# A change to a kernel

A Trainium2 kernel in raw Bass. Each change is traced through the code before it is run; then its result is given, and at the end why.

## The inputs

From the reference program:

~~~python
kernel_name = 'mk_decoder_preln_d1_seqx_r4_7512d7'
~~~

The reference program's inputs, by name, type and shape:

~~~text
x: float32 [1, 2048, 256]
ctx_1024: float32 [1, 1601, 256]
L0_attn_W1_q: float32 [64, 512]
L0_attn_W2_q: float32 [64, 512]
L0_attn_W1_k: float32 [64, 256]
L0_attn_W2_k: float32 [64, 256]
L0_attn_Wv: float32 [256, 256]
L0_attn_bv: float32 [256]
L0_attn_Wo: float32 [256, 256]
L0_attn_bo: float32 [256]
L0_xattn_Wq: float32 [256, 256]
L0_xattn_Wk: float32 [256, 256]
L0_xattn_Wv: float32 [256, 256]
L0_xattn_Wo: float32 [256, 256]
L0_xattn_bo: float32 [256]
L0_ffn_gate_query: float32 [16, 256]
L0_ffn_log_temp: float32 []
L0_ffn_w1: float32 [16, 256, 1024]
L0_ffn_b1: float32 [16, 1024]
L0_ffn_w2: float32 [16, 1024, 256]
L0_ffn_b2: float32 [16, 256]
~~~

## The kernel

This version passes the check below. Parts that the changes do not touch are left out, as marked.

~~~python
from contextlib import ExitStack
import concourse.bass as bass
import numpy as np
from concourse import mybir
F32 = mybir.dt.float32
BF16 = mybir.dt.bfloat16
U32 = mybir.dt.uint32
I32 = mybir.dt.int32
ALU = mybir.AluOpType
ACT = mybir.ActivationFunctionType
AX_X = mybir.AxisListType.X
P = 128
T = 2048
D = 256
DK = D // P
S = 1601
H = 16
DH = D // H
VW = DH + 1
VB = H * VW + (32 - VW)
VP = 288
NC = 6
TB = T // P
TILE = 512
NT = T // TILE
BPT = TILE // P
SB = -(-S // P)
SP = 1604
ST = -(-S // TILE)
E = 16
CAP = 64
FF = 1024
NSLOT = 8
NCH = P // E
CHUNK = T // NCH
NBIAS = 3
EPS = 1e-5
SINK_ITERS = 6
LSCALE = 6.0 ** -0.5
BF16_ONES = float(np.array([0x3F803F80], np.uint32).view(np.float32)[0])
Q_PAIRS = [(0, 1), (0, 2), (0, 3), (1, 2), (1, 3), (2, 3)]
K_PAIRS = [(2, 3), (3, 1), (1, 2), (0, 3), (2, 0), (0, 1)]
Q_SLOTS = (0, 1, 0, 1, 2, 0)
K_SLOTS = (0, 0, 1, 1, 0, 2)
NS = len(Q_SLOTS)
def weave(steps, fill):
    out, done = [], 0
    for i, s in enumerate(steps):
        upto = len(fill) * (i + 1) // len(steps)
        out += [s] + fill[done:upto]
        done = upto
    return [s for s in out if s[0] != "gap"]
def build_plan():
    quads, w = [], [0]
    def attend(kind, j):
        out = []
        for g in range(4):
            blocks = BPT * (j + 1) if kind == "self" else SB
            for i in range(blocks):
                n = len(quads)
                quads.append((kind, j, g, i, i == blocks - 1))
                out += [[("scores", n, 0)], [("scores", n, 1)]]
                if n:
                    k, jj, gg, _, end = quads[n - 1]
                    out.append([("pv", n - 1)] + ([("o_evac", k, jj, gg, n - 1)] if end else []))
        return out
    def load_x(kind, j):
        use = []
        for b in range(BPT * j, BPT * j + BPT):
            use.append((b, w[0]))
            w[0] += 1
        return use
    def norm_steps(use, kind):
        s = [("x_load", kind, b, u) for b, u in use]
        s += [("stats", kind, b, u) for b, u in use]
        return s
    def prep(j):
        use = load_x("prep", j)
        s = norm_steps(use, "prep") + [("carry", j)]
        for n, (b, u) in enumerate(use):
            s += [("norm", "prep", b, u), ("x_turn", "prep", b, u)]
            if n:
                s += [("project", use[n - 1][0])]
        s += [("project", use[-1][0]), ("carry_out", j)]
        turns = [("lines", j)] + [("gap",)] * 10
        for b, _ in use:
            turns += [("line_turn", b), ("gap",)]
        return s, turns + [("line_load", j)]
    def join(kind, j):
        use = load_x(kind, j)
        s = [("x_load", kind, b, u) for b, u in use]
        for n in range(len(use) + (4 if kind == "cross" else 1)):
            if 0 <= n - 1 < len(use):
                s += [("a_turn", kind, *use[n - 1])]
            if n < len(use):
                s += [("o_turn", kind, *use[n])]
            if 0 <= n - 1 < len(use):
                s += [("out_proj", kind, *use[n - 1])]
            if kind == "cross" and 0 <= n - 2 < len(use):
                s += [("norm", "cross", *use[n - 2]), ("x_turn", "cross", *use[n - 2])]
            if kind == "cross" and 0 <= n - 3 < len(use):
                s += [("gate", use[n - 3][0])]
        return s
    def query(j):
        use = load_x("query", j)
        head = norm_steps(use, "query") + [("gap",)]
        for b, u in use:
            head += [("norm", "query", b, u), ("x_turn", "query", b, u)]
        head += [("x_query", j, m) for m in range(DK)]
        body = []
        for b, _ in use:
            m = [("max", j, b, h, c) for h in range(H) for c in range(ST)]
            if b > BPT * j:
                m[4:4] = [("shift", j, b - 1)]
                m[12:12] = [("shift_turn", j, b - 1)]
            body += m
        b = BPT * j + BPT - 1
        end = [("shift", j, b), ("gap",), ("gap",), ("shift_turn", j, b), ("shift_load", j)] + [("gap",)] * 10
        return head, body, end
    ctx = []
    for t in range(ST):
        ctx += [("ctx_k", t, 0), ("ctx_k", t, 1)]
        ctx += [("ctx_v", b) for b in range(BPT * t, min(BPT * t + BPT, SB), 2)]
        ctx += [("ctx_load", t)]
    p0, turns = prep(0)
    at = p0.index(("carry", 0))
    third = len(ctx) // 3
    plan = p0[:at] + weave(p0[at:], ctx[:third])
    def run(steps, fill):
        for s in weave([("quad", s) for s in steps], fill):
            if s[0] == "quad":
                plan.extend(s[1])
            else:
                plan.append(s)
    def mix(head, steps, fill):
        n = min(len(fill), len(steps))
        out = []
        for a, z in zip(steps[:n], fill[:n]):
            out += [a, z]
        return head + out + steps[n:] + fill[n:]
    def behind_lines(turns, head):
        return turns[:1] + head[:BPT] + turns[1:] + head[BPT:]
    def late(steps, head):
        at = len(steps) - 3 * len(head)
        out = steps[:at]
        for i, h in enumerate(head):
            out += [h] + steps[at + 3 * i:at + 3 * i + 3]
        return out
    p1, turns1 = prep(1)
    plan += turns[:1] + p1[:BPT] + weave(turns[11:], ctx[third:2 * third])
    plan += weave(p1[BPT:], ctx[2 * third:])
    p2, turns2 = prep(2)
    run(attend("self", 0), behind_lines(turns1, p2))
    sa1, sa2, sa3 = (attend("self", j) for j in (1, 2, 3))
    run(sa1[:21], [("gap",)] * 2 + join("self", 0))
    p3, turns3 = prep(3)
    run(sa1[21:], behind_lines(turns2, p3))
    run(sa2[:33], [("gap",)] * 2 + join("self", 1))
    head, body, end = query(0)
    fill = behind_lines(turns3, head) + [("query_load", 0)] + [("gap",)] * 16
    early = (len(body) + 3 * len(fill)) // 6
    run(sa2[33:], fill + body[:early])
    jn = [("gap",)] * 4 + join("self", 2)
    later = body[early + 40:] + end
    run(sa3[:45], mix([], jn, body[early:early + 40]))
    head, body, next_end = query(1)
    run(sa3[45:], late(later, head))
    for j in range(NT - 1):
        xa = attend("cross", j)
        jn = join("self", 3) if j == 0 else join("cross", j - 1)
        fill = mix(jn[:BPT] + [("query_load", j + 1), ("gap",), ("gap",)], jn[BPT:], [("gap",)] * 8 + body)
        fill += next_end
        if j == 0:
            for e in range(3):
                fill.insert(len(fill) // 2 + 30 * e, ("weights", e))
        if j + 2 < NT:
            head, body, next_end = query(j + 2)
            fill = late(fill, head)
        run(xa, fill)
    xa = attend("cross", NT - 1)
    run(xa[:36], [("gap",)] * 4 + join("cross", NT - 2))
    jn = join("cross", NT - 1)
    run(xa[36:], jn[:BPT])
    jn = jn[BPT:]
    plan += [("pv", len(quads) - 1), ("o_evac", "cross", NT - 1, 3, len(quads) - 1)]
    plan += jn
    g_use = {}
    G_STEPS = ("ctx_k", "ctx_v", "x_turn", "project", "line_turn", "o_turn", "a_turn", "out_proj", "x_query", "max",
               "shift_turn", "gate")
    for s in plan:
        if s[0] in G_STEPS:
            assert s not in g_use
            g_use[s] = len(g_use)
    return plan, quads, g_use
def decoder_layer(nc, x, ctx_t, w_self, w_o, w_xq, w_xk, w_xv, w_xo, bv, bo, xbo, gate_t, log_temp, w1, b1, w2, b2, out):
    PLAN, QUADS, G_USE = build_plan()
    n_plan = len(PLAN)
    where = {s: n for n, s in enumerate(PLAN)}
    line_d = nc.dram_tensor("line_d", (2, 3, H * NC, T), BF16, kind="Internal").ap()
    xk_d = nc.dram_tensor("xk_d", (3, D, SP), BF16, kind="Internal").ap()
    xq_d = nc.dram_tensor("xq_d", (3, D, T), BF16, kind="Internal").ap()
    shift_d = nc.dram_tensor("shift_d", (3, H, T), BF16, kind="Internal").ap()
    x1_d = nc.dram_tensor("x1_d", (T, D), F32, kind="Internal").ap()
    xn_d = nc.dram_tensor("xn_d", (T, D), F32, kind="Internal").ap()
    affin_d = nc.dram_tensor("affin_d", (T, E), F32, kind="Internal").ap()
    ctx = ExitStack()
    with ctx:
        def sb(name, shape, dt=F32):
            return ctx.enter_context(nc.sbuf_tensor(name, shape, dt))
        def sem(name):
            return ctx.enter_context(nc.semaphore(name))
        self_region = sb("self_region", [P, 16896])
        k_line = self_region[:, 0:8192].bitcast(BF16).rearrange("p (a t) -> p a t", a=8)
        v_self = self_region[:, 8192:8192 + TB * VP].rearrange("p (b v) -> p b v", b=TB)
        q_line = [self_region[:, 12800 + 2048 * r:14848 + 2048 * r].bitcast(BF16).rearrange("p (a t) -> p a t", a=8)
                  for r in range(2)]
        cross_region = sb("cross_region", [P, H * SP // 2 + SB * VP])
        k_cross = cross_region[:, 0:H * SP // 2].bitcast(BF16).rearrange("p (h s) -> p h s", h=H)
        v_cross = cross_region[:, H * SP // 2:].rearrange("p (b v) -> p b v", b=SB)
        probs = sb("probs", [P, 4, 2, TILE])
        probs_flat = probs[:, :, :, :].rearrange("p a b c -> p (a b c)")
        ctx_sb = probs_flat[:, 0:DK * S].rearrange("p (k s) -> p k s", k=DK)
        even_region = sb("even_region", [P, 4096])
        raw = even_region[:, 0:1024].rearrange("p (b n) -> p b n", b=BPT)
        lines = even_region[:, 1024:1792].rearrange("p (s h c) -> p s h c", s=8, h=H)
        lines_t = even_region[:, 1792:2560].rearrange("p (s h c) -> p s h c", s=8, h=H)
        line_parts = even_region[:, 2560:3712].bitcast(BF16).rearrange("p (s q n) -> p s q n", s=8, q=3)
        line_n2 = even_region[:, 3712:3840]
        line_rn = even_region[:, 3840:3968]
        q_cross = [even_region[:, 0:4096].bitcast(BF16).rearrange("p (h t) -> p h t", h=H),
                   self_region[:, 0:4096].bitcast(BF16).rearrange("p (h t) -> p h t", h=H)]
        slots = [self_region[:, 4096 * (s + 1):4096 * (s + 2)] for s in range(3)]
        slots += [cross_region[:, 4096 * s:4096 * (s + 1)] for s in range(4)]
        slots += [probs_flat]
        o_region = sb("o_region", [P, 4 * TILE])
        o_sb = o_region[:, :].rearrange("p (g t) -> p g t", g=4)
        wxk_sb = o_region[:, 0:512].rearrange("p (k n) -> p k n", k=DK)
        wxv_sb = o_region[:, 512:1024].rearrange("p (k n) -> p k n", k=DK)
        xn_t = sb("xn_t", [P, DK, TILE + 1])
        carry = sb("carry", [P, DK])
        xb = sb("xb", [P, 4, D])
        xn = sb("xn", [P, 2, D])
        bn = sb("bn", [P, 4, 6])
        mv = sb("mv", [P, 4, 2])
        rstd = sb("rstd", [P, 4])
        attn = sb("attn", [P, D])
        rsum = sb("rsum", [P, H])
        attn_t = sb("attn_t", [P, DK, P])
        late_region = sb("late_region", [P, 384])
        line_t = late_region[0:H * NC, :].bitcast(BF16).rearrange("p (a t) -> p a t", a=6)
        wself_sb = sb("wself_sb", [P, DK, 640])
        parts_a = sb("parts_a", [P, 3, TILE], BF16)
        rest = sb("rest", [P, TILE])
        shift_parts = sb("shift_parts", [P, 3, H], BF16)
        shift_t = sb("shift_t", [3 * H, TILE], BF16)
        shift_f = sb("shift_f", [P, 2, H])
        mx = sb("mx", [P, 2, H, ST])
        wo_sb = sb("wo_sb", [P, DK, D])
        wxq_sb = sb("wxq_sb", [P, DK, D])
        wxo_sb = sb("wxo_sb", [P, DK, D])
        gate_sb = sb("gate_sb", [P, DK, E])
        bv_sb = sb("bv_sb", [P, D])
        bo_sb = sb("bo_sb", [P, D])
        xbo_sb = sb("xbo_sb", [P, D])
        ident = sb("ident", [P, P])
        identb = sb("identb", [P, P], BF16)
        half = sb("half", [P, 1])
        parts_ctx = [parts_a[:, :, :],
                     probs_flat[:, 3328:4096].bitcast(BF16).rearrange("p (q t) -> p q t", q=3)]
        parts_q = [parts_a[:, :, :],
                   wself_sb[:, :, :].rearrange("p k n -> p (k n)")[:, 0:768].bitcast(BF16)
                   .rearrange("p (q t) -> p q t", q=3)]
        logits = sb("logits", [P, TB, E])
        wself_flat = wself_sb[:, :, :].rearrange("p k n -> p (k n)")
        sink = wself_flat[:, 768:1024].rearrange("p (b e) -> p b e", b=TB)
        turned = wself_flat[0:E, 1024:1280].rearrange("p (a n) -> p a n", a=2)
        ones = late_region[:, 0:P]
        tmp16 = late_region[:, P:P + 4 * E].rearrange("p (a e) -> p a e", a=4)
        temp = sb("temp", [P, 2])
        affin = logits
        affin_r = sink.rearrange("p b e -> p (b e)")
        chunk_v = o_region[:, 0:CHUNK]
        best_v = o_region[:, CHUNK:CHUNK + CAP]
        best_i = o_region[:, CHUNK + CAP:CHUNK + 2 * CAP].bitcast(U32)
        best_f = o_region[:, CHUNK + 2 * CAP:CHUNK + 3 * CAP]
        cand_v = o_region[0:E, 512:512 + NCH * CAP]
        cand_i = o_region[0:E, 1024:1024 + NCH * CAP]
        tops = shift_t[0:E, :].bitcast(F32)[:, 0:3 * CAP].rearrange("p (a n) -> p a n", a=3)
        chunk_steps = late_region[:, P + 4 * E:P + 4 * E + NCH]
# ... lines 290 to 302 left out
        ps = [ctx.enter_context(nc.psum_tensor(f"scores{r}", [P, 2, TILE], F32)) for r in range(2)]
        po = ctx.enter_context(nc.psum_tensor("po", [P, TILE], F32))
        pg = [ctx.enter_context(nc.psum_tensor(f"g{r}", [P, TILE], F32)) for r in range(3)]
        s_w = {n: sem(f"w_{n}") for n in ("ctx", "xk", "xv", "self", "rest")}
        const_ready = sem("const_ready")
        v_ones = sem("v_ones")
        k_ones = sem("k_ones")
        g_full = sem("g_full")
        g_free = sem("g_free")
        dve_step = sem("dve_step")
        scores_full = sem("scores_full")
        exp_done = sem("exp_done")
        mask_done = sem("mask_done")
# ... lines 316 to 318 left out
        x_biased = sem("x_biased")
        x_stored = [sem(f"x_stored{r}") for r in range(4)]
        var_ready = sem("var_ready")
        rstd_ready = sem("rstd_ready")
# ... lines 323 to 328 left out
        parts_stored = [sem(f"parts_stored{r}") for r in range(2)]
        ctx_loaded = sem("ctx_loaded")
# ... lines 331 to 349 left out
        def g_at(step):
            return G_USE[step]
# ... lines 352 to 355 left out
        def count_before(test, step):
            return sum(1 for s in PLAN[:where[step]] if test(s))
        splits = [s for s in PLAN if s[0] in ("ctx_k", "x_query")]
        norms = [s for s in PLAN if s[0] == "norm"]
        stats = [(s[1], s[2], s[3]) for s in PLAN if s[0] == "stats" or (s[0] == "out_proj" and s[1] == "cross")]
        joins = [s for s in PLAN if s[0] == "out_proj"]
        biased = [s for s in PLAN if s[0] == "x_load" and s[1] in ("self", "cross")]
# ... lines 363 to 367 left out
        mask_no = {n: m for m, n in enumerate(masks)}
        last_quad = {}
        for n, (kind, j, g, i, end) in enumerate(QUADS):
# ... lines 371 to 374 left out
        def quad_cols(n):
            kind, j, g, i, _ = QUADS[n]
            off = max(0, i - BPT * j) * P if kind == "self" else 0
            rows = min(P, S - i * P) if kind == "cross" else P
            return off, rows
        ctx_splits = sum(1 for s in splits if s[0] == "ctx_k")
        ctx_parts = [-(-ctx_splits // 2), ctx_splits // 2]
        ctx_users = [g_at(s) for s in PLAN if s[0] in ("ctx_k", "ctx_v")]
        NG = len(G_USE)
# ... lines 384 to 389 left out
        TG = {s: NG + n for n, s in enumerate(tail)}
        def tail_full(dve, name):
            dve.wait_ge(g_full, TG[name] + 1)
            return pg[TG[name] % 3]
        def tail_bank(pe, name):
            pe.wait_ge(g_free, TG[name] - 2)
            return pg[TG[name] % 3]
        def load_w1(eng, e):
            s = e % NSLOT
            eng.dma_start(slots[s][:, 0:2048].rearrange("p (k n) -> p k n", k=2),
                          w1[e].rearrange("(k p) n -> p k n", p=P)).then_inc(w1_loaded[s], 16)
        def load_w2(eng, e):
            s = e % NSLOT
            eng.dma_start(slots[s][:, 2048:4096].rearrange("p (k n) -> p k n", k=8),
                          w2[e].rearrange("(k p) n -> p k n", p=P)).then_inc(w2_loaded[s], 16)
        def load_line_side(eng, j, side):
            cols = slice(j * TILE, (j + 1) * TILE)
            slots_of, dst = ((Q_SLOTS, q_line[j % 2]), (K_SLOTS, k_line[:, :, cols]))[side]
            for s, part in enumerate(slots_of):
                src = line_d[side, part, :, cols].rearrange("(a e c) t -> c e a t", e=2, c=NC)
                for e in range(2):
                    eng.dma_start(dst[64 * e + s * NC:64 * e + (s + 1) * NC, :, :],
                                  src[:, e, :, :]).then_inc(lines_loaded[j], 16)
        block = ctx.enter_context(nc.Block())
        @block.sync
        def _(sp):
# ... lines 416 to 436 left out
            for step in PLAN:
                kind = step[0]
                if kind == "x_load":
                    plain_load(step)
                elif kind == "stats" and step[3] == 0:
                    sp.dma_start(ctx_sb, ctx_t.rearrange("(k p) s -> p k s", p=P)).then_inc(s_w["ctx"], 16)
                    sp.dma_start(wxk_sb, w_xk.rearrange("(k p) n -> p k n", p=P)).then_inc(s_w["xk"], 16)
                    sp.dma_start(wxv_sb, w_xv.rearrange("(k p) n -> p k n", p=P)).then_inc(s_w["xv"], 16)
                    for dst, src in ((wo_sb, w_o), (wxq_sb, w_xq), (wxo_sb, w_xo)):
                        sp.dma_start(dst[:, :, :], src.rearrange("(k p) n -> p k n", p=P)).then_inc(s_w["rest"], 16)
# ... lines 447 to 450 left out
                elif kind in ("ctx_k", "x_query"):
                    n = splits.index(step)
                    r = n % 2
                    sp.wait_ge(parts_ready, n + 1)
                    if kind == "ctx_k":
                        _, t, m = step
                        n_keys = min(TILE, S - t * TILE)
                        dst = xk_d[:, m * P:(m + 1) * P, t * TILE:t * TILE + n_keys]
                        src = parts_ctx[r][:, :, 0:n_keys]
                    else:
                        _, j, m = step
                        dst = xq_d[:, m * P:(m + 1) * P, j * TILE:(j + 1) * TILE]
                        src = parts_q[r]
                    sp.dma_start(dst.rearrange("q p n -> p q n"), src).then_inc(parts_stored[r], 16)
                    n_parts[r] += 1
                elif kind == "ctx_load":
                    t = step[1]
                    n_keys = min(TILE, S - t * TILE)
                    for r in range(2):
                        sp.wait_ge(parts_stored[r], 16 * n_parts[r])
                    for s, part in enumerate(K_SLOTS):
                        sp.dma_start(k_cross[s * DH:(s + 1) * DH, :, t * TILE:t * TILE + n_keys],
                                     xk_d[part, :, t * TILE:t * TILE + n_keys].rearrange("(h d) n -> d h n", d=DH)
                                     ).then_inc(ctx_loaded, 16)
                elif kind == "query_load":
                    j = step[1]
                    for r in range(2):
                        sp.wait_ge(parts_stored[r], 16 * n_parts[r])
                    if j == 1:
                        sp.wait_ge(pv_done, last_quad["self", NT - 1] + 1)
                    if j >= 2:
                        sp.wait_ge(pv_done, last_quad["cross", j - 2] + 1)
                    for s, part in enumerate(Q_SLOTS):
                        sp.dma_start(q_cross[j % 2][s * DH:(s + 1) * DH, :, :],
                                     xq_d[part, :, j * TILE:(j + 1) * TILE].rearrange("(h d) n -> d h n", d=DH)
                                     ).then_inc(query_loaded[j], 16)
                elif kind == "line_turn":
# ... lines 488 to 492 left out
                elif kind == "line_load":
# ... lines 494 to 498 left out
                    if j:
                        load_line_side(sp, j, 1)
                elif kind == "out_proj":
                    _, which, b, u = step
                    r = u % 4
# ... lines 504 to 533 left out
            def load_biases(i):
                for e in range(2):
                    rows = slice(CAP * e, CAP * (e + 1))
                    for dst, src in ((b1_sb, b1), (b2_sb, b2)):
                        sp.dma_start(dst[i % NBIAS][rows, :], src[2 * i + e].partition_broadcast(CAP)
                                     ).then_inc(bias_loaded[i % NBIAS], 16)
# ... lines 540 to 544 left out
            def next_w1(i):
                sp.wait_ge(g_full, TG["h", i, 1] + 1)
                for e in range(2 * i + NSLOT, 2 * i + 2 + NSLOT):
                    load_w1(sp, e)
# ... lines 549 to 556 left out
                    for e in range(2 * i + NSLOT, 2 * i + 2 + NSLOT):
                        load_w2(sp, e)
        @block.gpsimd
        def _(pool):
            pool.memset(half[:, :], -0.5).then_inc(const_ready, 1)
            pool.memset(ident[:, :], 0.0).then_inc(const_ready, 1)
            pool.memset(identb[:, :], 0.0).then_inc(const_ready, 1)
            pool.wait_ge(const_ready, 3)
            for m in (ident, identb):
                pool.affine_select(out=m[:, :], in_=m[:, :], compare_op=ALU.not_equal, fill=1.0, base=0,
                                   pattern=[[-1, P]], channel_multiplier=1).then_inc(const_ready, 1)
            pool.wait_ge(const_ready, 5)
            pool.memset(cross_region[NS * DH:P, 0:H * SP // 2], BF16_ONES).then_inc(k_ones, 1)
            pool.wait_ge(k_ones, 1)
            for step in PLAN:
                kind = step[0]
                if kind == "stats" or (kind == "out_proj" and step[1] == "cross"):
                    u = step[3]
                    pool.wait_ge(var_ready, stat_no[u] + 1)
                    pool.tensor_tensor(rstd[:, u % 4:u % 4 + 1], mv[:, u % 4, 1:2], half[:, 0:1],
                                       ALU.pow).then_inc(rstd_ready, 1)
                elif kind == "x_load" and step[1] in ("self", "cross"):
                    u = step[3]
                    if u == biased[0][3]:
                        pool.wait_ge(s_w["rest"], 128)
                    pool.wait_ge(x_loaded[u % 4], 16 * (u // 4 + 1))
                    pool.tensor_tensor(xb[:, u % 4, :], xb[:, u % 4, :], (bo_sb if step[1] == "self" else xbo_sb)[:, :],
                                       ALU.add).then_inc(x_biased, 1)
                elif kind == "scores" and step[1] in mask_no:
                    _, n, e = step
                    off, _ = quad_cols(n)
                    s = 2 * n + e
                    pool.wait_ge(exp_done, s + 1)
                    d = probs[:, s % 4, :, off:off + P]
                    pool.affine_select(out=d, in_=d, compare_op=ALU.is_ge, fill=0.0, base=0,
                                       pattern=[[0, 2], [1, P]], channel_multiplier=-1).then_inc(mask_done, 1)
            pool.wait_ge(line_stored, 16 * TB)
            pool.memset(ones[:, :], 1.0).then_inc(const_ready, 1)
            pool.memset(chunk_steps[:, 0:NCH - 1], float(CHUNK)).then_inc(const_ready, 1)
            pool.memset(chunk_steps[:, NCH - 1:NCH], 1.0).then_inc(const_ready, 1)
            pool.wait_ge(const_ready, 8)
            pool.affine_select(out=chunk_steps[:, 0:NCH - 1], in_=chunk_steps[:, 0:NCH - 1], compare_op=ALU.is_ge,
                               fill=0.0, base=-E, pattern=[[-E, NCH - 1]], channel_multiplier=1
                               ).then_inc(const_ready, 1)
            pool.wait_ge(g_free, TG["tops"] + 1)
# ... lines 602 to 620 left out
                        out, bass.IndirectOffsetOnAxis(idx_scatter[:, 2 * i + e:2 * i + e + 1], 0), y_e[i][rows, :], None,
                        compute_op=ALU.add).then_inc(scattered, 16)
            pool.wait_ge(scattered, 16 * E)
        @block.scalar
        def _(act):
            act.wait_ge(s_w["rest"], 128)
            act.activation(temp[:, 1:2], temp[:, 0:1], ACT.Exp).then_inc(temp_ready, 1)
            for step in PLAN:
                if step[0] == "scores":
                    _, n, e = step
                    off, rows = quad_cols(n)
                    s = 2 * n + e
                    if s == 0:
                        act.wait_ge(g_free, max(ctx_users) + 1)
                        for r in range(2):
                            act.wait_ge(parts_stored[r], 16 * ctx_parts[r])
                    act.wait_ge(scores_full, s + 1)
                    if s >= 4:
                        act.wait_ge(pv_done, (s - 4) // 2 + 1)
                    act.activation(probs[0:rows, s % 4, :, off:], ps[s % 2][0:rows, :, off:], ACT.Exp,
                                   scale=LSCALE if QUADS[n][0] == "self" else 1.0).then_inc(exp_done, 1)
                elif step[0] == "o_evac":
                    _, which, j, gi, n = step
                    act.wait_ge(pv_done, n + 1)
                    e = evac_no[which, j, gi]
                    if e >= 4:
                        users = [g_at(s) for s in PLAN if s[0] == "o_turn" and s[1] == evacs[e - 4][1]
                                 and s[2] // BPT == evacs[e - 4][2]]
                    else:
                        users = ctx_users
                    act.wait_ge(g_full, max(users) + 1)
                    act.copy(o_sb[:, gi, :], po[:, :]).then_inc(o_free, 1)
                elif step == ("line_load", 0):
                    act.wait_ge(line_stored, 16 * BPT)
                    load_line_side(act, 0, 1)
                elif step[0] == "weights":
                    if step[1] == 0:
                        act.wait_ge(pv_done, last_quad["self", NT - 1] + 1)
                    load_w1(act, step[1])
                    load_w2(act, step[1])
            act.wait_ge(sink_ready, 1)
            act.activation(affin[:, :, :], sink[:, :, :], ACT.Exp).then_inc(sink_act, 1)
            act.wait_ge(sink_ready, 2)
            act.activation(tmp16[:, 3, :], tmp16[:, 2, :], ACT.Ln).then_inc(sink_act, 1)
            act.wait_ge(g_free, TG["col_back"] + 1)
            act.activation(affin[:, :, :], sink[:, :, :], ACT.Exp).then_inc(sink_act, 1)
            for i in range(E // 2):
                act.wait_ge(h_turned, i + 1)
                if i >= 2:
                    act.wait_ge(g_full, TG["y", i - 2] + 1)
                act.activation(h_t[i % 2], ps[i % 2][:, :, :].rearrange("p a b -> p (a b)"),
                               ACT.Gelu_apprx_tanh).then_inc(gelu_done, 1)
        @block.vector
        def _(dve):
            steps = [0]
            def link(ins):
                steps[0] += 1
                ins.then_inc(dve_step, 1)
                dve.wait_ge(dve_step, steps[0])
            def full(step):
                dve.wait_ge(g_full, g_at(step) + 1)
                return pg[g_at(step) % 3]
            def rsqrt(y, v, t):
                yi, vi = y.bitcast(I32), v.bitcast(I32)
                link(dve.tensor_scalar(yi, vi, 1, None, ALU.logical_shift_right))
                link(dve.tensor_scalar(yi, yi, -1.0, float(0x5F3759DF), ALU.mult, ALU.add))
                for _ in range(3):
                    link(dve.tensor_tensor(t, y, y, ALU.mult))
                    link(dve.tensor_tensor(t, t, v, ALU.mult))
                    link(dve.tensor_scalar(t, t, -0.5, 1.5, ALU.mult, ALU.add))
                    link(dve.tensor_tensor(y, y, t, ALU.mult))
            def block_stats(u):
                r = u % 4
                if u >= 4 and loads[u - 4][1] != "self":
                    dve.wait_ge(xn_ready, norm_no[u - 4] + 1)
                link(dve.bn_stats(bn[:, r, :], xb[:, r, :]))
                link(dve.bn_aggr(mv[:, r, :], bn[:, r, :]))
                dve.tensor_scalar(mv[:, r, 1:2], mv[:, r, 1:2], EPS, None, ALU.add).then_inc(var_ready, 1)
            def split(src, parts, n, g_count):
                link(dve.tensor_copy(parts[:, 0, 0:n], src))
                dve.tensor_tensor(rest[:, 0:n], src, parts[:, 0, 0:n], ALU.subtract).then_inc(g_free, 1)
                dve.wait_ge(g_free, g_count)
                link(dve.tensor_copy(parts[:, 1, 0:n], rest[:, 0:n]))
                dve.tensor_tensor(parts[:, 2, 0:n], rest[:, 0:n], parts[:, 1, 0:n],
                                  ALU.subtract).then_inc(parts_ready, 1)
            def parts_free(step):
                n = splits.index(step)
                if n >= 2:
                    dve.wait_ge(parts_stored[n % 2], 16 * (n // 2))
                    dve.wait_ge(parts_ready, n)
                return n % 2
# ... lines 712 to 716 left out
            for step in PLAN:
# ... lines 718 to 722 left out
                elif kind == "norm":
                    u = step[3]
                    n = norm_no[u]
                    r = n % 2
                    dve.wait_ge(rstd_ready, stat_no[u] + 1)
                    if n >= 2:
                        dve.wait_ge(g_full, g_at(("x_turn", *norms[n - 2][1:])) + 1)
                        dve.wait_ge(xn_ready, n - 1)
                        stores = sum(1 for s in norms[r:n - 1:2] if s[1] == "cross")
# ... lines 732 to 758 left out
                elif kind == "lines":
# ... lines 760 to 780 left out
                    if j:
                        dve.wait_ge(g_full, g_at(("line_turn", BPT * j - 1)) + 1)
                    l3 = lines.rearrange("p s h c -> p (s h) c")
                    link(dve.tensor_tensor(l3, l3, line_rn.unsqueeze(2).broadcast_to((P, 8 * H, NC)), ALU.mult))
# ... lines 785 to 814 left out
                elif kind == "o_turn":
# ... lines 816 to 818 left out
                    dve.tensor_tensor(attn[:, :].rearrange("p (h d) -> p h d", h=H), gv[:, :, 0:DH],
                                      rsum[:, :].unsqueeze(2).broadcast_to((P, H, DH)), ALU.mult).then_inc(g_free, 1)
                elif kind == "a_turn":
                    g = full(step)
                    dve.tensor_copy(attn_t[:, :, :], g[:, 0:DK * P].rearrange("p (k n) -> p k n", k=DK)
                                    ).then_inc(g_free, 1)
                elif kind == "out_proj":
                    _, which, b, u = step
                    g = full(step)
                    dve.wait_ge(x_biased, bias_no[u] + 1)
                    dve.tensor_tensor(xb[:, u % 4, :], g[:, 0:D], xb[:, u % 4, :], ALU.add).then_inc(g_free, 1)
                    if which == "cross":
                        dve.wait_ge(g_free, g_at(step) + 1)
                        block_stats(u)
                elif kind == "x_query":
                    g = full(step)
                    r = parts_free(step)
                    if step[1] == 0:
                        dve.wait_ge(g_full, g_at(("project", TB - 1)) + 1)
                    split(g[:, :], parts_q[r], TILE, g_at(step) + 1)
                elif kind == "max":
                    _, j, b, h, c = step
                    g = full(step)
                    n_keys = min(TILE, S - c * TILE)
                    dve.reduce_max(mx[:, b % 2, h, c:c + 1], g[:, 0:n_keys], AX_X).then_inc(g_free, 1)
                elif kind == "shift":
                    _, j, b = step
                    if b:
                        dve.wait_ge(g_full, g_at(("shift_turn", (b - 1) // BPT, b - 1)) + 1)
                    dve.wait_ge(g_free, g_at(("max", j, b, H - 1, ST - 1)) + 1)
                    f0, f1 = shift_f[:, 0, :], shift_f[:, 1, :]
                    link(dve.reduce_max(f0, mx[:, b % 2, :, :], AX_X))
# ... lines 851 to 867 left out
            def col_view(ap):
                return ap.rearrange("p b e -> p e b")
            def over_experts(v):
                return v.unsqueeze(2).broadcast_to((P, TB, E))
            def over_blocks(v):
                return v.unsqueeze(1).broadcast_to((P, TB, E))
# ... lines 874 to 889 left out
            dve.wait_ge(g_free, TG["col_turn"] + 1)
            dve.tensor_scalar(turned[:, 0, :], ones[0:E, :], turned[:, 1, 0:1], None, ALU.mult).then_inc(router_pe, 1)
            g = tail_full(dve, "col_back")
            dve.tensor_tensor(sink[:, :, :], sink[:, :, :], over_blocks(g[:, 0:E]), ALU.subtract).then_inc(g_free, 1)
# ... lines 894 to 945 left out
            def expert_in(i):
                g = tail_full(dve, ("xe", i))
                dve.tensor_copy(x_et[i % 2], g[:, 0:DK * P].rearrange("p (k n) -> p k n", k=DK)).then_inc(g_free, 1)
            def hidden(i):
                dve.wait_ge(bias_loaded[i % NBIAS], 64 * (i // NBIAS + 1))
                if i >= 2:
                    dve.wait_ge(h_turned, i - 1)
                for f in range(2):
                    g = tail_full(dve, ("h", i, f))
                    dve.tensor_tensor(h_sb[i % 2][:, f * TILE:(f + 1) * TILE], g[:, :],
                                      b1_sb[i % NBIAS][:, f * TILE:(f + 1) * TILE], ALU.add).then_inc(g_free, 1)
            def expert_out(i):
                g = tail_full(dve, ("y", i))
                if i >= 1:
                    dve.wait_ge(y_ready, 2 * i)
                dve.tensor_tensor(rest[:, 0:D], g[:, 0:D], b2_sb[i % NBIAS], ALU.add).then_inc(g_free, 1)
                dve.wait_ge(g_free, TG["y", i] + 1)
                dve.wait_ge(gates_gathered[i], 16)
                for e in range(2):
                    rows = slice(CAP * e, CAP * (e + 1))
                    dve.tensor_scalar(y_e[i][rows, :], rest[rows, 0:D], picked_affin[rows, i, 2 * i + e:2 * i + e + 1],
                                      None, ALU.mult).then_inc(y_ready, 1)
# ... lines 968 to 975 left out
        def _(pe):
            def bank(step):
                n = g_at(step)
                if n >= 3:
                    pe.wait_ge(g_free, n - 2)
                return pg[n % 3]
            def after(step):
                pe.wait_ge(g_free, g_at(step) + 1)
            def scores(n, e):
                kind, j, g, i, _ = QUADS[n]
                off, rows = quad_cols(n)
                if kind == "self" and g == 0 and i == 0 and e == 0:
                    pe.wait_ge(lines_loaded[j], 16 * 24)
                if kind == "cross" and g == 0 and i == 0 and e == 0:
                    pe.wait_ge(shift_loaded[j], 16)
                    pe.wait_ge(k_ones, 1)
                s = 2 * n + e
                if s >= 2:
                    pe.wait_ge(exp_done, s - 1)
                for a in range(2):
                    h = 4 * g + 2 * e + a
                    if kind == "self":
                        r = 64 * a
                        lhs = k_line[r:r + NS * NC, h // 2, i * P:(i + 1) * P]
                        rhs = q_line[j % 2][r:r + NS * NC, h // 2, off:]
                    else:
                        lhs = k_cross[0:NS * DH + 3, h, i * P:i * P + rows]
                        rhs = q_cross[j % 2][0:NS * DH + 3, h, :]
                    mm = pe.matmul(ps[s % 2][0:rows, a, off:], lhs, rhs, start=True, stop=True)
                mm.then_inc(scores_full, 1)
            def values(n):
                kind, j, g, i, end = QUADS[n]
                off, rows = quad_cols(n)
                if n in mask_no:
                    pe.wait_ge(mask_done, 2 * mask_no[n] + 2)
                else:
                    pe.wait_ge(exp_done, 2 * n + 2)
                if i == 0:
                    e = evac_no[kind, j, g]
                    if e:
                        pe.wait_ge(o_free, e)
                v = v_self if kind == "self" else v_cross
                for a in range(4):
                    h = 4 * g + a
# ... lines 1020 to 1025 left out
            for step in PLAN:
# ... lines 1027 to 1034 left out
                if kind == "ctx_k":
                    _, t, m = step
                    if step == ("ctx_k", 0, 0):
                        pe.wait_ge(s_w["ctx"], 16)
                        pe.wait_ge(s_w["xk"], 16)
                    n_keys = min(TILE, S - t * TILE)
# ... lines 1041 to 1057 left out
                elif kind == "project":
                    b = step[1]
                    if b == 0:
                        pe.wait_ge(s_w["self"], 16)
                        pe.wait_ge(dve_step, 1)
                    pe.wait_ge(g_free, g_at([s for s in PLAN if s[:3] == ("x_turn", "prep", b)][0]) + 1)
                    c = (b % BPT) * P
                    for k in range(DK):
# ... lines 1066 to 1082 left out
                elif kind == "a_turn":
                    after(("o_turn", *step[1:]))
                    for k in range(DK):
                        mm = pe.transpose(g[:, k * P:(k + 1) * P], attn[:, k * P:(k + 1) * P], ident[:, :])
                elif kind == "out_proj":
                    if step == joins[0]:
                        pe.wait_ge(s_w["rest"], 128)
                    after(("a_turn", *step[1:]))
                    for k in range(DK):
                        mm = pe.matmul(g[:, 0:D], attn_t[:, k, :], (wo_sb if step[1] == "self" else wxo_sb)[:, k, :],
                                       start=(k == 0), stop=(k == DK - 1))
                elif kind == "x_query":
                    _, j, m = step
                    after([s for s in PLAN if s[:3] == ("x_turn", "query", BPT * j + BPT - 1)][0])
                    for k in range(DK):
                        mm = pe.matmul(g[:, :], wxq_sb[:, k, m * P:(m + 1) * P], xn_t[:, k, 1:1 + TILE],
                                       start=(k == 0), stop=(k == DK - 1))
                elif kind == "max":
                    _, j, b, h, c = step
                    if b % BPT == 0 and h == 0 and c == 0:
                        pe.wait_ge(query_loaded[j], 16 * NS)
                        pe.wait_ge(ctx_loaded, 16 * NS * ST)
                    n_keys = min(TILE, S - c * TILE)
                    q = (b % BPT) * P
                    mm = pe.matmul(g[:, 0:n_keys], q_cross[j % 2][0:NS * DH, h, q:q + P],
                                   k_cross[0:NS * DH, h, c * TILE:c * TILE + n_keys], start=True, stop=True)
                elif kind == "shift_turn":
                    b = step[2]
                    pe.wait_ge(shift_split, b + 1)
                    mm = pe.transpose(g[:, :].bitcast(BF16)[0:3 * H, 0:P],
                                      shift_parts[:, :, :].rearrange("p q h -> p (q h)"), identb[:, :])
                elif kind == "gate":
                    b = step[1]
                    after([s for s in PLAN if s[:3] == ("x_turn", "cross", b)][0])
                    c = 1 + (b % BPT) * P
                    for k in range(DK):
                        mm = pe.matmul(g[:, 0:E], xn_t[:, k, c:c + P], gate_sb[:, k, :],
                                       start=(k == 0), stop=(k == DK - 1))
                mm.then_inc(g_full, 1)
            g = tail_bank(pe, "col_turn")
            pe.wait_ge(router_pe, 1)
            pe.transpose(g[0:E, 0:P], tmp16[:, 1, :], ident[:, :]).then_inc(g_full, 1)
            g = tail_bank(pe, "col_back")
            pe.wait_ge(router_pe, 2)
            pe.matmul(g[:, 0:E], turned[:, 0, :], ident[0:E, 0:E], start=True, stop=True).then_inc(g_full, 1)
            pe.wait_ge(const_ready, 6)
            for it in range(SINK_ITERS):
                g = tail_bank(pe, ("col_sum", it))
                pe.wait_ge(router_pe, 3 + it)
                pe.matmul(g[:, 0:E], ones[:, :], tmp16[:, 1, :], start=True, stop=True).then_inc(g_full, 1)
            g = tail_bank(pe, "aff")
            pe.wait_ge(router_pe, 4 + SINK_ITERS)
            pe.transpose(g[:, 0:P], affin_r[:, 0:P], ident[:, :])
            pe.transpose(g[:, P:2 * P], affin_r[:, P:2 * P], ident[:, :]).then_inc(g_full, 1)
            pe.wait_ge(router_pe, 5 + SINK_ITERS)
            for name, best in (("cand_v", best_v), ("cand_i", best_f)):
                g = tail_bank(pe, name)
                for c in range(NCH):
                    mm = pe.matmul(g[0:E, c * CAP:(c + 1) * CAP], ident[:, c * E:(c + 1) * E], best,
                                   start=True, stop=True)
                mm.then_inc(g_full, 1)
            g = tail_bank(pe, "tops")
            pe.wait_ge(router_pe, 6 + SINK_ITERS)
            pe.transpose(g[0:CAP, 0:E], tops[:, 2, :], ident[0:E, 0:E]).then_inc(g_full, 1)
            def expert_in(i):
                g = tail_bank(pe, ("xe", i))
                pe.wait_ge(gathered[i], 16)
                for k in range(DK):
                    mm = pe.transpose(g[:, k * P:(k + 1) * P], x_e[i][:, k * P:(k + 1) * P], ident[:, :])
                mm.then_inc(g_full, 1)
            def hidden(i):
                for e in range(2):
# ... lines 1155 to 1157 left out
                for f in range(2):
                    g = tail_bank(pe, ("h", i, f))
                    for k in range(DK):
                        for e in range(2):
                            w = slots[(2 * i + e) % NSLOT][:, 0:2048].rearrange("p (k n) -> p k n", k=DK)
                            mm = pe.matmul(g[CAP * e:CAP * (e + 1), :], x_et[i % 2][:, k, CAP * e:CAP * (e + 1)],
                                           w[:, k, f * TILE:(f + 1) * TILE], start=(k == 0), stop=(k == DK - 1))
                    mm.then_inc(g_full, 1)
            def turn_hidden(i):
                pe.wait_ge(g_free, TG["h", i, 1] + 1)
                if i >= 2:
                    pe.wait_ge(gelu_done, i - 1)
                else:
                    pe.wait_ge(exp_done, 2 * len(QUADS))
                pt = ps[i % 2][:, :, :].rearrange("p a b -> p (a b)")
                for f in range(8):
                    mm = pe.transpose(pt[:, f * P:(f + 1) * P], h_sb[i % 2][:, f * P:(f + 1) * P], ident[:, :])
                mm.then_inc(h_turned, 1)
            def expert_out(i):
                g = tail_bank(pe, ("y", i))
                pe.wait_ge(gelu_done, i + 1)
                for n in range(2 * i, 2 * i + 2):
                    pe.wait_ge(w2_loaded[n % NSLOT], 16 * (n // NSLOT + 1))
                for f in range(8):
                    for e in range(2):
                        w = slots[(2 * i + e) % NSLOT][:, 2048:4096].rearrange("p (k n) -> p k n", k=8)
                        mm = pe.matmul(g[CAP * e:CAP * (e + 1), 0:D],
                                       h_t[i % 2][:, f * P + CAP * e:f * P + CAP * (e + 1)], w[:, f, :],
                                       start=(f == 0), stop=(f == 7))
                mm.then_inc(g_full, 1)
            expert_in(0)
            hidden(0)
# ... lines 1190 to 1195 left out
def kernel(**inputs):
# ... lines 1197 to 1199 left out
    def turned(name):
        return np.ascontiguousarray(np.asarray(inputs[name]).T)
    def array(name):
        return np.ascontiguousarray(np.asarray(inputs[name]))
# ... lines 1204 to 1225 left out
    args = [nc.dram_tensor(f"in_{n}", a.shape, mybir.dt.from_np(a.dtype), kind="ExternalInput").ap()
            for n, a in layout.items()]
    out = nc.dram_tensor("out", (T, D), F32, kind="ExternalOutput").ap()
# ... lines 1229 to 1232 left out
~~~

## The check

Each version is built for the chip and then run in the instruction-level simulator with its race detector on. The run must end, and the outputs must be finite and agree with the reference within bounds. A version can fail by a data race, a semaphore race, a deadlock, NaN or inf, wrong values, a read of memory that it has not written, or a refusal by the build. The simulator fills memory that was never written with NaN and refuses most reads of bytes that still belong to an earlier tile.

## Change 1, to the kernel above

~~~diff
--- before.py
+++ after.py
@@ -31,6 +31,7 @@
 CAP = 64
 FF = 1024
 NSLOT = 8
+NONES = 8
 NCH = P // E
 CHUNK = T // NCH
 NBIAS = 3
@@ -121,11 +122,9 @@
     for t in range(ST):
         ctx += [("ctx_k", t, 0), ("ctx_k", t, 1)]
         ctx += [("ctx_v", b) for b in range(BPT * t, min(BPT * t + BPT, SB), 2)]
-        ctx += [("ctx_load", t)]
-    p0, turns = prep(0)
-    at = p0.index(("carry", 0))
+    p0, turns0 = prep(0)
     third = len(ctx) // 3
-    plan = p0[:at] + weave(p0[at:], ctx[:third])
+    plan = list(p0)
     def run(steps, fill):
         for s in weave([("quad", s) for s in steps], fill):
             if s[0] == "quad":
@@ -147,17 +146,17 @@
             out += [h] + steps[at + 3 * i:at + 3 * i + 3]
         return out
     p1, turns1 = prep(1)
-    plan += turns[:1] + p1[:BPT] + weave(turns[11:], ctx[third:2 * third])
-    plan += weave(p1[BPT:], ctx[2 * third:])
+    plan += turns0[:1] + p1[:BPT] + weave(turns0[11:], ctx[:third])
+    sa0, sa1, sa2, sa3 = (attend("self", j) for j in range(NT))
+    run(sa0, p1[BPT:] + turns1[:1] + weave(turns1[11:], ctx[third:2 * third]))
+    run(sa1[:21], [("gap",)] * 2 + join("self", 0))
     p2, turns2 = prep(2)
-    run(attend("self", 0), behind_lines(turns1, p2))
-    sa1, sa2, sa3 = (attend("self", j) for j in (1, 2, 3))
-    run(sa1[:21], [("gap",)] * 2 + join("self", 0))
+    run(sa1[21:], p2 + turns2[:1] + weave(turns2[11:], ctx[2 * third:])
+        + [("ctx_load",)] + [("ones", i) for i in range(NONES)])
+    run(sa2[:33], [("gap",)] * 2 + join("self", 1))
     p3, turns3 = prep(3)
-    run(sa1[21:], behind_lines(turns2, p3))
-    run(sa2[:33], [("gap",)] * 2 + join("self", 1))
     head, body, end = query(0)
-    fill = behind_lines(turns3, head) + [("query_load", 0)] + [("gap",)] * 16
+    fill = p3 + behind_lines(turns3, head) + [("query_load", 0)] + [("gap",)] * 16
     early = (len(body) + 3 * len(fill)) // 6
     run(sa2[33:], fill + body[:early])
     jn = [("gap",)] * 4 + join("self", 2)
@@ -219,7 +218,11 @@
         v_cross = cross_region[:, H * SP // 2:].rearrange("p (b v) -> p b v", b=SB)
         probs = sb("probs", [P, 4, 2, TILE])
         probs_flat = probs[:, :, :, :].rearrange("p a b c -> p (a b c)")
-        ctx_sb = probs_flat[:, 0:DK * S].rearrange("p (k s) -> p k s", k=DK)
+        ctx_sb = cross_region[:, 0:DK * S].rearrange("p (k s) -> p k s", k=DK)
+        wxk_sb = cross_region[:, 3264:3776].rearrange("p (k n) -> p k n", k=DK)
+        wxv_sb = cross_region[:, 3776:4288].rearrange("p (k n) -> p k n", k=DK)
+        parts_ctx = [cross_region[:, 4288 + 768 * r:5056 + 768 * r].bitcast(BF16).rearrange("p (q t) -> p q t", q=3)
+                     for r in range(2)]
         even_region = sb("even_region", [P, 4096])
         raw = even_region[:, 0:1024].rearrange("p (b n) -> p b n", b=BPT)
         lines = even_region[:, 1024:1792].rearrange("p (s h c) -> p s h c", s=8, h=H)
@@ -234,8 +237,6 @@
         slots += [probs_flat]
         o_region = sb("o_region", [P, 4 * TILE])
         o_sb = o_region[:, :].rearrange("p (g t) -> p g t", g=4)
-        wxk_sb = o_region[:, 0:512].rearrange("p (k n) -> p k n", k=DK)
-        wxv_sb = o_region[:, 512:1024].rearrange("p (k n) -> p k n", k=DK)
         xn_t = sb("xn_t", [P, DK, TILE + 1])
         carry = sb("carry", [P, DK])
         xb = sb("xb", [P, 4, D])
@@ -265,8 +266,6 @@
         ident = sb("ident", [P, P])
         identb = sb("identb", [P, P], BF16)
         half = sb("half", [P, 1])
-        parts_ctx = [parts_a[:, :, :],
-                     probs_flat[:, 3328:4096].bitcast(BF16).rearrange("p (q t) -> p q t", q=3)]
         parts_q = [parts_a[:, :, :],
                    wself_sb[:, :, :].rearrange("p k n -> p (k n)")[:, 0:768].bitcast(BF16)
                    .rearrange("p (q t) -> p q t", q=3)]
@@ -464,13 +463,12 @@
                     sp.dma_start(dst.rearrange("q p n -> p q n"), src).then_inc(parts_stored[r], 16)
                     n_parts[r] += 1
                 elif kind == "ctx_load":
-                    t = step[1]
-                    n_keys = min(TILE, S - t * TILE)
+                    sp.wait_ge(g_full, max(ctx_users) + 1)
                     for r in range(2):
-                        sp.wait_ge(parts_stored[r], 16 * n_parts[r])
+                        sp.wait_ge(parts_stored[r], 16 * ctx_parts[r])
                     for s, part in enumerate(K_SLOTS):
-                        sp.dma_start(k_cross[s * DH:(s + 1) * DH, :, t * TILE:t * TILE + n_keys],
-                                     xk_d[part, :, t * TILE:t * TILE + n_keys].rearrange("(h d) n -> d h n", d=DH)
+                        sp.dma_start(k_cross[s * DH:(s + 1) * DH, :, 0:S],
+                                     xk_d[part, :, 0:S].rearrange("(h d) n -> d h n", d=DH)
                                      ).then_inc(ctx_loaded, 16)
                 elif kind == "query_load":
                     j = step[1]
@@ -566,8 +564,6 @@
                 pool.affine_select(out=m[:, :], in_=m[:, :], compare_op=ALU.not_equal, fill=1.0, base=0,
                                    pattern=[[-1, P]], channel_multiplier=1).then_inc(const_ready, 1)
             pool.wait_ge(const_ready, 5)
-            pool.memset(cross_region[NS * DH:P, 0:H * SP // 2], BF16_ONES).then_inc(k_ones, 1)
-            pool.wait_ge(k_ones, 1)
             for step in PLAN:
                 kind = step[0]
                 if kind == "stats" or (kind == "out_proj" and step[1] == "cross"):
@@ -582,6 +578,18 @@
                     pool.wait_ge(x_loaded[u % 4], 16 * (u // 4 + 1))
                     pool.tensor_tensor(xb[:, u % 4, :], xb[:, u % 4, :], (bo_sb if step[1] == "self" else xbo_sb)[:, :],
                                        ALU.add).then_inc(x_biased, 1)
+                elif kind == "ones":
+                    if step[1] == 0:
+                        pool.wait_ge(g_full, max(ctx_users) + 1)
+                        for r in range(2):
+                            pool.wait_ge(parts_stored[r], 16 * ctx_parts[r])
+                    here = PLAN[:where[step]]
+                    pool.wait_ge(rstd_ready, sum(1 for t in here if t[0] == "stats" or t[:2] == ("out_proj", "cross")))
+                    pool.wait_ge(x_biased, sum(1 for t in here if t in biased))
+                    pool.wait_ge(mask_done, sum(1 for t in here if t[0] == "scores" and t[1] in mask_no))
+                    n = H * SP // 2 // NONES
+                    pool.memset(cross_region[NS * DH:P, step[1] * n:(step[1] + 1) * n], BF16_ONES).then_inc(k_ones, 1)
+                    pool.wait_ge(k_ones, step[1] + 1)
                 elif kind == "scores" and step[1] in mask_no:
                     _, n, e = step
                     off, _ = quad_cols(n)
@@ -630,10 +638,6 @@
                     _, n, e = step
                     off, rows = quad_cols(n)
                     s = 2 * n + e
-                    if s == 0:
-                        act.wait_ge(g_free, max(ctx_users) + 1)
-                        for r in range(2):
-                            act.wait_ge(parts_stored[r], 16 * ctx_parts[r])
                     act.wait_ge(scores_full, s + 1)
                     if s >= 4:
                         act.wait_ge(pv_done, (s - 4) // 2 + 1)
@@ -646,9 +650,7 @@
                     if e >= 4:
                         users = [g_at(s) for s in PLAN if s[0] == "o_turn" and s[1] == evacs[e - 4][1]
                                  and s[2] // BPT == evacs[e - 4][2]]
-                    else:
-                        users = ctx_users
-                    act.wait_ge(g_full, max(users) + 1)
+                        act.wait_ge(g_full, max(users) + 1)
                     act.copy(o_sb[:, gi, :], po[:, :]).then_inc(o_free, 1)
                 elif step == ("line_load", 0):
                     act.wait_ge(line_stored, 16 * BPT)
@@ -988,7 +990,7 @@
                     pe.wait_ge(lines_loaded[j], 16 * 24)
                 if kind == "cross" and g == 0 and i == 0 and e == 0:
                     pe.wait_ge(shift_loaded[j], 16)
-                    pe.wait_ge(k_ones, 1)
+                    pe.wait_ge(k_ones, NONES)
                 s = 2 * n + e
                 if s >= 2:
                     pe.wait_ge(exp_done, s - 1)
@@ -1101,7 +1103,7 @@
                     _, j, b, h, c = step
                     if b % BPT == 0 and h == 0 and c == 0:
                         pe.wait_ge(query_loaded[j], 16 * NS)
-                        pe.wait_ge(ctx_loaded, 16 * NS * ST)
+                        pe.wait_ge(ctx_loaded, 16 * NS)
                     n_keys = min(TILE, S - c * TILE)
                     q = (b % BPT) * P
                     mm = pe.matmul(g[:, 0:n_keys], q_cross[j % 2][0:NS * DH, h, q:q + P],
~~~

### Trace

1. Hunks in order:
   - `NONES = 8` is new.
   - `ctx` loses its per-tile `("ctx_load", t)`. The plan is reordered: context work moves into self attention 0 and 1, followed by one `("ctx_load",)` and eight `("ones", i)`.
   - `ctx_sb`, `wxk_sb`, `wxv_sb` and `parts_ctx` move into `cross_region`; their homes in `probs`, `o_region` and `parts_a` are dropped.
   - SP's `ctx_load` becomes six DMAs over `0:S`, behind waits on `g_full` and `parts_stored`.
   - Pool's single startup memset becomes eight, each incrementing `k_ones`.
   - ACT loses its `s == 0` waits and the `ctx_users` wait of the first four evacuations.
   - PE waits for `k_ones` 8 and `ctx_loaded` 96.

2. Layout. `cross_region` has 16*1604/2 = 12832 words of `k_cross`, then 13*288 = 3744 of `v_cross`. `ctx_sb` takes 0 to 3202, `wxk_sb` 3264 to 3776, `wxv_sb` 3776 to 4288, and `parts_ctx` 4288 to 5056 and 5056 to 5824. Each part buffer holds 768 words, or 1536 bf16, which is 3*512. None overlap, and all end below `v_cross` at 12832, so `ctx_v` results may be written while these live. No allocation grows.

3. Plan lists. ST = 4 gives eight `ctx_k`; `ctx_v` gives 2+2+2+1 = 7, so 15 steps and `third` = 5. `turns` holds `lines`, ten gaps, then four turns with gaps and `line_load`, so `turns0[11:]` starts at the first `line_turn`. `line_load 0` precedes `sa0`, `line_load 1` lies in the `sa0` fill, 2 in `sa1`, and 3 in `sa2[33:]`. Each precedes its own attention.

4. Does the new order of `load_x` calls break the slot numbers? Calls now run prep0 (u 0-3), prep1 (4-7), self0 (8-11), prep2 (12-15), self1 (16-19), prep3 (20-23), query0 (24-27). The `x_load` steps enter PLAN in that order, so an index such as `loads[u - 4]` still means the load four earlier. Prep after self occurs at u = 12; the old plan had it at u = 16. `block_stats` skips its `xn_ready` wait there; the last stats user of the slot is u = 4, whose `norm` DVE passed earlier in its FIFO, with the `link` waits after it. `plain_load` is hidden, so its reuse waits rest on unseen lines.

5. Does the carry between preps survive? The self joins have no `norm` or `x_turn`, so `xn_t` is not overwritten between prep1, prep2 and prep3. Query 0's turns come after `p3` in the fill. `raw` and `lines` are also kept in turn: `turns1` precedes `p2`, and `turns2` precedes `p3`.

6. Quads and evacuations. `attend` is called for 0 to 3 in order, so the numbering holds. The last `pv` and `o_evac` of self 0 sit at `sa1` index 2. With a join fill of about 19 items over 21 steps, two gaps and four loads come before the first `o_turn`, so it follows. Self 1's first `o_evac` is at index 26, beyond `sa1[:21]`, so the `o_turn` users of `e >= 4` come earlier in PLAN.

7. The removed ACT waits. The `s == 0` waits on `g_free` and `parts_stored` kept `Exp` from overwriting `ctx_sb` and `parts_ctx[1]` in `probs`. Neither lives there now, and `slots[7]` uses `probs_flat` only in the expert phase. The evacuation wait guarded `wxk_sb` and `wxv_sb` in `o_region`; both have moved. `act.wait_ge(pv_done, n + 1)` still orders the read of `po`. No protection of a live buffer goes with them.

8. Could `ctx_load` overwrite live staging bytes? Its six DMAs write partitions 0 to 95 over the words of `ctx_sb`, the weights and the parts. `sp.wait_ge(g_full, max(ctx_users) + 1)` covers the matmul readers; the TensorE page of the Trainium skill states that MATMULs complete in program order. Eight `ctx_k` splits give `ctx_parts` = [4, 4], so `parts_stored[r]` must reach 64, exactly the total of the four DMAs each. Those DMAs read the parts and write `xk_d`, so both hazards close. DVE's last touches precede them through `parts_ready`.

9. Can an `x_query` store satisfy that 64 early? SP issues such stores only after `ctx_load` in its own order, and SP itself has waited for 64 by then. Pool's identical wait is therefore met only by the context stores. In line with the DMA page of the Trainium skill, the full count of everything issued is required.

10. Shapes of the merged load: destination `k_cross[16s:16s+16, :, 0:1601]`, source `"(h d) n -> d h n"`, both 16 x 16 x 1601 bf16. Partitions are dim 0 and rows are contiguous runs. Six DMAs give 96 = `16 * NS`, PE's new value at the first `max` of each j. Column indices stop at 1601, so the pad columns 1601 to 1603 are not read.

11. The ones. `n` = 12832 // 8 = 1604 words exactly; the first chunk covers 0 to 1604, a middle one 6416 to 8020, the last 11228 to 12832. Partitions 96 to 127 are disjoint from the key DMAs. Chunk 0 waits for `g_full` and both `parts_stored`, closing writes over the staging bytes; later chunks follow on Pool behind `k_ones`. `pe.wait_ge(k_ones, NONES)` precedes the cross scores that read rows 96 to 98. `max` reads only 0 to 95, so it needs no ones.

12. Could Pool block on itself? `rstd_ready` counts `stats` and cross `out_proj`, `x_biased` counts biased loads, and `mask_done` counts masked `scores`, all in `PLAN[:where[step]]`. Pool issues exactly one increment for each of these before the step, so every target is reachable.

13. Deadlock between engines. The `ctx_load` and `ones` targets refer to context steps earlier in PLAN. SP's stores need `parts_ready` from earlier splits, and DVE's `parts_free` needs earlier stores. `g_free` rotation follows G_USE, built from the same PLAN. ACT's `line_load 0` precedes the first scores. The printed waits all point backwards.

14. Early bytes: SP fills `ctx_sb` and weights at the first `stats`, and PE waits for `s_w["ctx"]` and `s_w["xk"]` before `("ctx_k", 0, 0)`. The startup ones memset that would now collide with this DMA is removed. The `xv` wait is not printed; its semaphore name is unchanged.

15. Query tail: the fill now has about 78 items and `body` 262, so `early` = 82. The slices 82, 122 and the rest preserve the order of `max` and `shift`; `query_load 0` still follows `turns3`.

16. No fault has been found. The riskiest new access is the key DMA and ones memset over staging bytes; the `g_full` wait together with `parts_stored` at 64 closes it. The remaining doubt is in hidden waits that might assume the old load order. The forecast is a pass.

Verdict before the run: it passes the check (chance of passing: 85 in 100).

### Result

The version passed the check. It also gave the right result on a Trainium2 chip.

## Why change 1 passed

A near version failed with a data race:

~~~text
RaceCondition: Serialization hazard (Pool instruction with Q7 core 6 writing SBUF partitions 96-111 then Pool instruction with Q7 core 0 writing SBUF partitions 96-111): the earlier instruction is Pool instruction #85 and engine Pool is only synchronized with Pool instructions through #83 when the current instruction issues; two Q7 cores both reading, or both writing, the same 16 SBUF partitions at the same time can corrupt data and hang the Pool engine (seen on trn2 hardware). Make the Pool engine wait for the earlier instruction's completion before it issues the current one.
Earlier instruction:
[cut]
~~~

From that version to this one:

~~~diff
--- before.py
+++ after.py
@@ -584,4 +584,8 @@
                         for r in range(2):
                             pool.wait_ge(parts_stored[r], 16 * ctx_parts[r])
+                    here = PLAN[:where[step]]
+                    pool.wait_ge(rstd_ready, sum(1 for t in here if t[0] == "stats" or t[:2] == ("out_proj", "cross")))
+                    pool.wait_ge(x_biased, sum(1 for t in here if t in biased))
+                    pool.wait_ge(mask_done, sum(1 for t in here if t[0] == "scores" and t[1] in mask_no))
                     n = H * SP // 2 // NONES
                     pool.memset(cross_region[NS * DH:P, step[1] * n:(step[1] + 1) * n], BF16_ONES).then_inc(k_ones, 1)
~~~

The risky place is the eight `ones` memsets, now among Pool's other work. Each writes `cross_region[NS * DH:P, ...]`, start partition 96, so the Q7 cores count from there: core 0 writes 96-111. A Pool instruction over 128 partitions from 0 has core 6 writing 96-111.

The near version's message names that pair of cores: core 6 first, then core 0, with Pool synchronised only through #83, so not with #85. It does not print #85's operation; likely it is an `rstd` `tensor_tensor`, a bias add or a mask `affine_select`.

The added lines close it: waits on `rstd_ready`, `x_biased` and `mask_done`, each for the count of such steps in `PLAN[:where[step]]`, so every earlier Pool instruction of the loop has completed before the memset issues. `pool.wait_ge(k_ones, step[1] + 1)` orders the memset before whatever follows; it stands in both versions. In the kernel before the change, `pool.wait_ge(const_ready, 5)` and `pool.wait_ge(k_ones, 1)` did both jobs for the single memset.

The rule on two cores and the same 16 partitions comes from the message; the GPSIMD page of the Trainium skill agrees that consecutive Pool instructions are no barrier between cores.

The trace in hindsight. The forecast was right, but the risk that the near version proves was not named. Step 12 met the three deciding waits and tested them only for deadlock ("Could Pool block on itself?"); what they order was not asked. Step 11 checked the memsets against the key DMAs, staging bytes and PE readers, and those reasons hold. Step 16 calls the staging overwrite riskiest; the run shows another place that breaks without its own lines.

One number is off. Step 6: "about 19 items" is 18: two gaps, four loads, four each of `o_turn`, `a_turn`, `out_proj`. Its conclusion stands. Step 1 says that context work moves into self attention 0 and 1; only the last ten of the fifteen context steps do. The first five, `ctx[:third]`, are woven with `turns0[11:]` and run before `sa0`.

Step 4 left `plain_load` open and step 16 hidden waits; the pass settles both for the simulator, and the correct chip result shows no harm in that run.

To carry over. When a Pool instruction that starts at a non-zero partition is moved among Pool instructions that start at 0, check that Pool waits for completion on both sides of it, since different Q7 cores may then touch the same 16 partitions.
